# Second layer norm's full-precision rows for the ten in-loop tiles moved from the scalar engine to GpSimd, with the semaphore counts and guards adjusted

A Trainium2 kernel in raw Bass, reviewed for correctness before it was run.

## The reference

~~~python
import numpy as np
import jax
import jax.numpy as jnp
def _softmax(x, axis=-1):
    return jax.nn.softmax(x, axis=axis)
def _gelu(x):
    return jax.nn.gelu(x, approximate=True)
def _silu(x):
    return jax.nn.silu(x)
def _sigmoid(x):
    return jax.nn.sigmoid(x)
def _layernorm(x, axis=-1, eps=1e-05):
    m = jnp.mean(x, axis=axis, keepdims=True)
    v = jnp.var(x, axis=axis, keepdims=True)
    return (x - m) / jnp.sqrt(v + eps)
def _scatter_add(tgt, idx, src, axis=0):
    return tgt.at[idx].add(src)
def _segment_sum(src, seg, n):
    return jax.ops.segment_sum(src, seg, n)
kernel_name = 'mk_flamingo_gated_d1_seqx_r4_a3a7af'
def setup_inputs(seed: int=0):
    np.random.seed(seed)
    _w = jnp.asarray
    def _rec_inputs():
        import jax
        import jax.numpy as jnp
        _rk = jax.random.key(seed)
        x = 2.818e-05 + 1 * jax.random.normal(jax.random.fold_in(_rk, 1), (16, 256, 256), jnp.float32)
        _lenS = 256 - jax.random.randint(jax.random.fold_in(_rk, 7), (16,), 0, max(1, 256 // 4) + 1, jnp.int32)
        _lenS2 = 256 - jax.random.randint(jax.random.fold_in(_rk, 8), (16,), 0, max(1, 256 // 4) + 1, jnp.int32)
        _ctx_1024P = jax.random.normal(jax.random.fold_in(_rk, 11), (16, 16, 256), jnp.float32)
        _ctx_1024c = jax.random.dirichlet(jax.random.fold_in(_rk, 511), 0.3 * jnp.ones((16,), jnp.float32), (16, 256))
        _ctx_1024t = jnp.einsum('bsk,bkd->bsd', _ctx_1024c, _ctx_1024P)
        _ctx_1024t = _ctx_1024t * jax.lax.rsqrt(jnp.mean(jnp.square(_ctx_1024t)) + 1e-12) * 0.953939
        ctx_1024 = 7.22013e-05 + 1.00017 * (_ctx_1024t + 0.3 * jax.random.normal(jax.random.fold_in(_rk, 611), (16, 256, 256), jnp.float32))
        _g = jax.random.normal(jax.random.fold_in(_rk, 9001), (2, 1), jnp.float32)
        _g = jnp.sign(_g) * jnp.maximum(jnp.abs(_g), 1.0) + (_g == 0) * 1.0
        g_xattn = _g[0]
        g_ffn = _g[1]
        return (x, ctx_1024, g_xattn, g_ffn)
    x, ctx_1024, g_xattn, g_ffn = _rec_inputs()
    def _L0_xattn_setup():
        import jax, jax.numpy as jnp
        import numpy as np
        INPUT_SIZE = 256
        HIDDEN_SIZE = 256
        key = jax.random.key(seed)
        kq, kc, k1, k2, k3 = jax.random.split(key, 5)
        B, LQ, LC = (8, 256, 512)
        q = jax.random.normal(kq, (B, LQ, INPUT_SIZE), dtype=jnp.float32)
        c = jax.random.normal(kc, (B, LC, INPUT_SIZE), dtype=jnp.float32)
        s = 1.0 / np.sqrt(INPUT_SIZE)
        wq = jax.random.normal(k1, (INPUT_SIZE, HIDDEN_SIZE), dtype=jnp.float32) * s
        wk = jax.random.normal(k2, (INPUT_SIZE, HIDDEN_SIZE), dtype=jnp.float32) * s
        wv = jax.random.normal(k3, (INPUT_SIZE, HIDDEN_SIZE), dtype=jnp.float32) * s
        return {'q': q, 'c': c, 'wq': wq, 'wk': wk, 'wv': wv}
    _L0_xattn_all = _L0_xattn_setup()
    _L0_xattn_in = {k: v for k, v in _L0_xattn_all.items() if k in ('wq', 'wk', 'wv')}
    del _L0_xattn_all
    def _L0_ffn_setup():
        import jax, jax.numpy as jnp
        import numpy as np
        TOP_K = 2
        key = jax.random.key(seed)
        ks = jax.random.split(key, 5)
        B, S, D, H, E = (2, 512, 256, 704, 8)
        x = jax.random.normal(ks[0], (B, S, D), dtype=jnp.float32)
        Wg = jax.random.normal(ks[1], (E, D), dtype=jnp.float32) * 0.02
        W1 = jax.random.normal(ks[2], (E, H, D), dtype=jnp.float32) * 0.02
        W2 = jax.random.normal(ks[3], (E, H, D), dtype=jnp.float32) * 0.02
        W3 = jax.random.normal(ks[4], (E, D, H), dtype=jnp.float32) * 0.02
        return {'x': x, 'Wg': Wg, 'W1': W1, 'W2': W2, 'W3': W3}
    _L0_ffn_all = _L0_ffn_setup()
    _L0_ffn_in = {k: v for k, v in _L0_ffn_all.items() if k in ('Wg', 'W1', 'W2', 'W3')}
    del _L0_ffn_all
    return {'x': x, 'ctx_1024': ctx_1024, 'g_xattn': g_xattn, 'g_ffn': g_ffn, 'L0_xattn_wq': _L0_xattn_in['wq'], 'L0_xattn_wk': _L0_xattn_in['wk'], 'L0_xattn_wv': _L0_xattn_in['wv'], 'L0_ffn_Wg': _L0_ffn_in['Wg'], 'L0_ffn_W1': _L0_ffn_in['W1'], 'L0_ffn_W2': _L0_ffn_in['W2'], 'L0_ffn_W3': _L0_ffn_in['W3']}
def reference(x, ctx_1024, g_xattn, g_ffn, L0_xattn_wq, L0_xattn_wk, L0_xattn_wv, L0_ffn_Wg, L0_ffn_W1, L0_ffn_W2, L0_ffn_W3):
    import jax
    import jax.numpy as jnp
    def _L0_xattn_ref(q, c, wq, wk, wv):
        import jax, jax.numpy as jnp
        import numpy as np
        INPUT_SIZE = 256
        HIDDEN_SIZE = 256
        Q = jnp.einsum('bld,dh->blh', c, wq)
        K = jnp.einsum('bld,dh->blh', q, wk)
        V = jnp.einsum('bld,dh->blh', q, wv)
        attn = jnp.einsum('bch,bqh->bcq', Q, K)
        attn = jax.nn.softmax(attn, axis=2)
        out = jnp.einsum('bcq,bqh->bch', attn, V)
        return out
    def _L0_ffn_ref(x, Wg, W1, W2, W3):
        import jax, jax.numpy as jnp
        import numpy as np
        TOP_K = 2
        B, S, D = x.shape
        E = Wg.shape[0]
        xt = x.reshape(B * S, D)
        scores = xt @ Wg.T
        topk_scores, topk_idx = jax.lax.top_k(scores, TOP_K)
        gate = jax.nn.silu(jnp.einsum('td,ehd->teh', xt, W1))
        up = jnp.einsum('td,ehd->teh', xt, W2)
        y = jnp.einsum('teh,edh->ted', gate * up, W3)
        onehot = jax.nn.one_hot(topk_idx, E, dtype=x.dtype)
        w = jnp.einsum('tke,tk->te', onehot, topk_scores)
        out = jnp.einsum('te,ted->td', w, y)
        return out.reshape(B, S, D)
    x = x + jnp.tanh(g_xattn[0]) * _L0_xattn_ref(ctx_1024, _layernorm(x, axis=-1), L0_xattn_wq, L0_xattn_wk, L0_xattn_wv)
    x = x + jnp.tanh(g_ffn[0]) * _L0_ffn_ref(_layernorm(x, axis=-1), L0_ffn_Wg, L0_ffn_W1, L0_ffn_W2, L0_ffn_W3)
    return x
_drawn_inputs = setup_inputs
def setup_inputs(seed=0):
    import zlib
    import numpy as np
    out = dict(_drawn_inputs(seed))
    spreads = {}
    factors = {'L0_ffn_Wg': 5.229, 'L0_ffn_W1': 4.704, 'L0_ffn_W2': 4.632, 'L0_ffn_W3': 4.647}
    for name, (base, spread) in spreads.items():
        noise = np.random.default_rng([zlib.crc32(name.encode()), seed]).standard_normal(out[name].shape)
        drawn = base * np.exp(spread * noise) if base else spread * noise
        out[name] = jnp.asarray(drawn.astype(out[name].dtype))
    for name, factor in factors.items():
        out[name] = (out[name] * factor).astype(out[name].dtype)
    return out
~~~

## The kernel before

This version passed the check below.

Parts that the change does not touch are left out, as marked.

~~~python
from contextlib import ExitStack
import numpy as np
import concourse.bass as bass
from concourse import mybir
ALU = mybir.AluOpType
ACT = mybir.ActivationFunctionType
F32 = mybir.dt.float32
BF16 = mybir.dt.bfloat16
F16 = mybir.dt.float16
I32 = mybir.dt.int32
U32 = mybir.dt.uint32
AX_X = mybir.AxisListType.X
P = 128
EPS = 1e-5
TOP_K = 2
ONE = 1 << 23
XN_EXP = 11
def gated_cross_attention_and_experts(nc, x, ctxT, g_xattn, g_ffn, wqT, wkT, wv, WgT, W1T, W2T, W3T, out):
    B, S, D = x.shape
    E = WgT.shape[1]
    H = W3T.shape[0]
    T = B * S
    KD = D // P
    KT = S // P
    NT = T // P
    KF = H // P
    HL = H - KF * P
    KH = KF + 1
    KM = 2 * KF + 1
    HM = KF * P
    N2 = 2 * P
    HB = H // 2
    HEAD = 31
    ROW = D + 16
    W_AT, ID_AT = D, D + E
    RING = 10
    REGION = T + P
    MOE_TILES = (TOP_K * T + E * (P - 1)) // P
    BANK = 512
    ARENA = 6656
    COUNTED = 8
    COUNT_STEP = 13
    ROWS = 3
    PAIRS = 32
    SINGLES = MOE_TILES - 2 * PAIRS
    SLOTS = PAIRS + SINGLES
    EARLY = 8
    LATE_PAIRS = PAIRS - EARLY
    LATE = LATE_PAIRS + SINGLES
    AT_STEP = {2: 0, 3: 1, 5: 2, 6: 3, 8: 4, 9: 5, 11: 6, 12: 7, 14: 8, 15: 9}
    AT_PAIR = {0: 10, 1: 11, 2: 12, 3: 13, 4: 14, 5: 15}
    IN_STEPS = len(AT_STEP)
    STEP_OF = {m: n for n, m in AT_STEP.items()}
# ... lines 54 to 58 left out
    PARTS = [(0, 0), (1, 0), (0, 1)]
    CONSTS = 2
    UNROLL = 8
# ... lines 62 to 68 left out
    xs = nc.dram_tensor("rows_by_expert", (E * REGION, ROW), F32, kind="Internal").ap()
    with ExitStack() as ctx:
        def sb(name, shape, dt=F32):
            return ctx.enter_context(nc.sbuf_tensor(name, shape, dt))
        def sem(name):
            return ctx.enter_context(nc.semaphore(name))
        psum = ctx.enter_context(nc.psum_tensor("psum", [P, 8, BANK], F32))
        bank = [psum[:, i, :] for i in range(8)]
        arena = ctx.enter_context(nc.sbuf_tensor("arena", [P, ARENA], F32))
# ... lines 78 to 113 left out
        silu_first = sb("silu_first", [P, 2])
        xa = sb("xa", [P, RING * KT, D])
        xn2r = sb("xn2r", [P, ROWS, KT, ROW])
        xn2f = carve(0, [KT, D])
        ctx_s = carve(1024, [2, KD, S])
        stats = sb("stats", [P, 2, KT, 6])
        mv1 = sb("mv1", [P, 2, KT, 2])
        mv2 = sb("mv2", [P, 2, KT, 2])
        var_eps = sb("var_eps", [P, 2, 2 * KT])
        rstd = sb("rstd", [P, 2, 2 * KT])
        shift = sb("shift", [P, 2, KT])
        wq_mean = sb("wq_mean", [P, KD])
        x_t = carve(3072, [KD, S])
# ... lines 127 to 157 left out
        row_i = sb("row_i", [1, MOE_TILES], I32)
        def x_at(m):
            return KT * (m % RING)
        def spare_room(at, shape):
# ... lines 162 to 185 left out
        hid_p = [carve(3072 + KH * N2, [2 * H]).bitcast(F16),
                 w12_in[:].rearrange("p a c h -> p (a c h)")[:, 4 * D:4 * D + 2 * H].bitcast(F16)]
        xg = xa[:].rearrange("p t d -> p (t d)")[:, x_at(6) * D:x_at(6) * D + 4 * ROW].rearrange("p (k h d) -> p k h d", k=2, h=2)
        meta = xg[:, :, :, D:ROW]
        wsum = sb("wsum", [P, 8])
# ... lines 191 to 213 left out
        s_x2st = [sem(f"s_x2st{k}") for k in range(2)]
        s_xf = sem("s_xf")
        s_xh = sem("s_xh")
        s_shift = sem("s_shift")
        s_dummy = sem("s_dummy")
        s_x = [sem(f"s_x_{k}") for k in range(RING)]
# ... lines 220 to 224 left out
        s_ve = sem("s_ve")
        s_rstd = sem("s_rstd")
        s_xn2 = sem("s_xn2")
        s_t1 = sem("s_t1")
# ... lines 229 to 242 left out
        s_t2 = sem("s_t2")
        s_t2_copied = sem("s_t2_copied")
        s_rt = sem("s_rt")
        s_rcopy = sem("s_rcopy")
# ... lines 247 to 315 left out
        def live(m):
            return 0 <= m < B
        def half_of(m):
            return (STEP_OF[m] + 1) % 2 if m < IN_STEPS else (m + 1) % 2
        def rstd_made(m):
            return STEP_OF[m] + 1 if m < IN_STEPS else B + 1 + m - IN_STEPS
        def alone(m):
            return m >= IN_STEPS or STEP_OF[m] - 1 not in AT_STEP
        def take_experts(eng, held, expert, i, n):
            eng.load(held[UNROLL - n:], e_i[0:1, bass.ds(i, n)])
# ... lines 326 to 336 left out
        def _(sp):
            def load_x(m):
                if m >= RING:
                    sp.wait_ge(s_xn2, m - RING + 1)
                    sp.wait_ge(s_x2st[m % 2], 16 * ((m - RING) // 2 + 1))
                sp.dma_start(xa[:, x_at(m):x_at(m) + KT, :], x_v[m]).then_inc(s_x[m % RING], 16)
            def load_ctx(m):
                at_least(sp, s_v, m - 1)
# ... lines 345 to 363 left out
            sp.dma_start(wg_s[:], WgT.rearrange("(c p) e -> p c e", p=P)).then_inc(s_w, 16)
            with nc.allow_non_contiguous_dma(reason="one gate to every partition"):
                sp.dma_start(gates[:, 0:1], g_xattn.rearrange("(a n) -> a n", a=1).to_broadcast([P, 1])).then_inc(s_gate, 16)
                sp.dma_start(gates[:, 1:2], g_ffn.rearrange("(a n) -> a n", a=1).to_broadcast([P, 1])).then_inc(s_gate, 16)
            load_w12(0)
            load_ctx(1)
            load_x(2)
            sp.wait_ge(s_const, CONSTS)
            sp.dma_start(out[T:T + P, :], zrow[:, 0:D]).then_inc(s_dummy, 16)
            load_x(3)
            load_w3(0)
            load_w12(1)
            for m in range(B):
                if live(m + 4):
                    load_x(m + 4)
                if live(m + 2):
                    load_ctx(m + 2)
                    load_w12(m + 2)
                if m % 2 == 1 and live(m + 1):
                    load_w3((m + 1) // 2)
            sp.wait_ge(s_map, 1)
            for k in range(2):
                sp.wait_ge(s_scat[k], 16 * KT * TOP_K * ((COUNTED + 1 - k) // 2))
                sp.wait_ge(s_x2st[k], 16 * 4)
            pad_at = [sp.alloc_register(f"pad_at_{e}") for e in range(E)]
            def pads():
                sp.wait_ge(s_pad_at, 1)
                sp.load(pad_at, pad_i[0:1, :])
                for e in range(E):
                    at = sp.snap(pad_at[e], min_val=e * REGION, max_val=e * REGION + T)
                    sp.dma_start(xs[bass.ds(at, P), :], zrow[:]).then_inc(s_pad, 16)
            def all_rows():
                for k in range(2):
                    sp.wait_ge(s_scat[k], 16 * KT * TOP_K * (B // 2))
                sp.wait_ge(s_pad, 16 * E)
                sp.wait_ge(s_map, 2)
            def moe_step(i, j, k4, u, on):
                k = k4 % 2
                if i == -1:
                    sp.wait_ge(s_xn2, 9)
                    sp.wait_ge(s_x2st[0], 16 * 5)
                if i == EARLY - 2:
                    pads()
                    all_rows()
                if on(i + 2):
                    at_least(sp, s_id, i + 1)
                    for h, (t, _, _) in enumerate(tiles(i + 2, (k4 + 2) % 4)):
                        at = sp.value_load(row_i[0:1, bass.ds(t, 1)], min_val=0, max_val=E * REGION - P)
                        sp.dma_start(xg[:, k, h, :], xs[bass.ds(at, P), :]).then_inc(s_row[k], 16)
            over_slots(sp, moe_step)
            for k in range(2):
                sp.wait_ge(s_add[k], 16 * ((MOE_TILES + 1 - k) // 2))
        @block.gpsimd
        def _(pool):
            pool.memset(ident[:], 0.0).then_inc(s_pool, 1)
            pool.memset(ones[:], 1.0).then_inc(s_pool, 1)
            pool.memset(zrow[:], 0.0).then_inc(s_pool, 1)
            pool.memset(upto[:], 1.0).then_inc(s_pool, 1)
            pool.wait_ge(s_pool, 4)
            pool.affine_select(out=ident[:], in_=ident[:], compare_op=ALU.not_equal, fill=1.0, base=0,
                               pattern=[[-1, P]], channel_multiplier=1).then_inc(s_pool, 1)
            pool.affine_select(out=before[:], in_=ones[:], compare_op=ALU.is_gt, fill=0.0, base=0,
                               pattern=[[1, P]], channel_multiplier=-1)
            pool.affine_select(out=upto[:], in_=upto[:], compare_op=ALU.is_ge, fill=0.0, base=0,
                               pattern=[[1, E], [-1, E]], channel_multiplier=0)
            pool.iota(zrow[:, ID_AT:ID_AT + 1].bitcast(I32), [[0, 1]], base=T, channel_multiplier=1)
            pool.memset(neg_half[:], -0.5)
            pool.memset(ones_f[:], 1.0)
            pool.memset(seen[:], 0.0)
            pool.memset(done[:], 0.0)
            pool.memset(xn2r[:], 0.0)
            pool.memset(gap[:], float(E * REGION))
            pool.wait_ge(s_pool, 5)
            pool.tensor_copy(ident16[:], ident[:])
            pool.iota(token[:], [[P, NT]], base=0, channel_multiplier=1)
            pool.iota(iota_e[:], [[1, E]], base=0, channel_multiplier=0, allow_small_or_imprecise_dtypes=True)
            pool.iota(region_of[:], [[REGION, E]], base=0, channel_multiplier=0, allow_small_or_imprecise_dtypes=True)
            pool.iota(iota_t[:], [[1, LATE]], base=0, channel_multiplier=0).then_inc(s_const, CONSTS)
            def deviations(n):
                k = n % 2
                m = AT_STEP.get(n + 1, None)
                a = KT if m is None else 0
                pool.wait_ge(s_mv1, n + 2)
                at_least(pool, s_exp, n)
                if m is not None:
                    pool.wait_ge(s_mv2, m + 1)
                    old = max([0] + [AT_STEP[i] + 1 for i in AT_STEP if i <= n - 1])
                    at_least(pool, s_rcopy, old)
                    at_least(pool, s_xf, old)
                    pool.tensor_scalar(var_eps[:, k, 0:KT], mv2[:, m % 2, :, 1], EPS, 2.0 ** (-2 * XN_EXP), ALU.add, ALU.mult)
                pool.tensor_scalar(var_eps[:, k, KT:2 * KT], mv1[:, 1 - k, :, 1], EPS, None, ALU.add).then_inc(s_ve, 1)
                pool.wait_ge(s_ve, n + 2)
                pool.tensor_tensor(rstd[:, k, a:2 * KT], var_eps[:, k, a:2 * KT], neg_half[:, a:2 * KT], ALU.pow).then_inc(s_rstd, 1)
            def second_deviations(m):
                k = half_of(m)
                pool.wait_ge(s_mv2, m + 1)
                pool.wait_ge(s_rcopy, m - 1)
                pool.wait_ge(s_xf, m - 1)
                pool.tensor_scalar(var_eps[:, k, 0:KT], mv2[:, m % 2, :, 1], EPS, 2.0 ** (-2 * XN_EXP), ALU.add, ALU.mult).then_inc(s_ve, 1)
                pool.wait_ge(s_ve, rstd_made(m))
                pool.tensor_tensor(rstd[:, k, 0:KT], var_eps[:, k, 0:KT], neg_half[:, 0:KT], ALU.pow).then_inc(s_rstd, 1)
            def scatter(m):
                k = m % 2
                pool.wait_ge(s_slot, m + 1)
                pool.wait_ge(s_xn2, m + 1)
                for t in range(KT):
                    for c in range(TOP_K):
                        col = t * TOP_K + c
                        pool.indirect_dma_start(
                            out=xs[:, :], out_offset=bass.IndirectOffsetOnAxis(ap=slot_i[:, k, col:col + 1], axis=0),
                            in_=xn2r[:, m % ROWS, t, :], in_offset=None).then_inc(s_scat[k], 16)
            def low_rows(m):
                r = m % ROWS
                pool.wait_ge(s_xf, m + 1)
                pool.wait_ge(s_xh, m + 1)
                pool.tensor_copy(xn2r[:, r, :, ID_AT].bitcast(I32), token[:, KT * m:KT * m + KT])
                pool.tensor_tensor(xn2r[:, r, :, D // 2:D].bitcast(F16), xn2f,
                                   xn2r[:, r, :, 0:D // 2].bitcast(F16), ALU.subtract).then_inc(s_xn2, 1)
            for n in range(-1, B):
                if live(n + 1):
                    deviations(n)
                if n in AT_STEP:
                    low_rows(AT_STEP[n])
                if n - 1 in AT_STEP:
                    scatter(AT_STEP[n - 1])
            second_deviations(IN_STEPS)
            pool.wait_ge(s_dummy, 16)
            def add_rows(i, h):
                t, half, t8 = tiles(i, i % 4)[h]
                if t % 2 == 1:
                    pool.wait_ge(s_add[0], 16 * half + 16)
                elif t > 0:
                    pool.wait_ge(s_add[1], 16 * half)
                pool.wait_ge(s_y_copied, t + 1)
                pool.indirect_dma_start(
                    out=out[:, :], out_offset=bass.IndirectOffsetOnAxis(ap=id_s[:, t8:t8 + 1], axis=0),
                    in_=y_s[:, t8 % 4, :], in_offset=None, compute_op=ALU.add).then_inc(s_add[t % 2], 16)
            for i in range(SLOTS + 1):
                if i == 0:
                    scatter(IN_STEPS - 1)
                if i + 1 in AT_PAIR:
                    second_deviations(AT_PAIR[i + 1])
                if i == len(AT_PAIR):
                    scatter(B - 1)
                if i == 1:
                    for k in range(2):
                        pool.wait_ge(s_x2st[k], 16 * (B // 2))
                if i >= 2 and pair(i - 2):
                    add_rows(i - 2, 1)
                if i in range(1, len(AT_PAIR)):
                    scatter(AT_PAIR[i - 1])
                if i >= 1:
                    add_rows(i - 1, 0)
                if i in AT_PAIR:
                    low_rows(AT_PAIR[i])
        @block.scalar
        def _(act):
            act.wait_ge(s_qk, 1)
            act.activation(qk[:], z_ps, ACT.Copy).then_inc(s_qk_copied, 1)
            def gates_of_branches():
                act.wait_ge(s_gate, 32)
                act.activation(tanh_g[:], gates[:], ACT.Tanh).then_inc(s_tanh, 1)
                act.wait_ge(s_tanh, 1)
            def copy_probs(m):
                act.wait_ge(s_pt, m + 1)
                act.activation(probs_t, pt_ps, ACT.Copy).then_inc(s_pt_copied, 1)
            def norm_rows(m):
                act.wait_ge(s_shift, m + 1)
                at_least(act, s_xn2, m)
                for t in range(KT):
                    ins = act.activation(xn2f[:, t, :], xa[:, x_at(m) + t, :], ACT.Identity,
                                         scale=rstd[:, half_of(m), t:t + 1], bias=shift[:, m % 2, t:t + 1])
                ins.then_inc(s_xf, 1)
            def copy_rows(m, at=t2_ps):
                act.wait_ge(s_t2, m + 1)
                act.activation(x2_t, at, ACT.Copy).then_inc(s_t2_copied, 1)
            def store_rows(m):
                act.wait_ge(s_x2, m + 1)
                at_least(act, s_x2st[m % 2], 16 * (m // 2))
                act.dma_start(out_v[m], xa[:, x_at(m):x_at(m) + KT, :]).then_inc(s_x2st[m % 2], 16)
            def exponents(m):
                k = m % 2
                act.wait_ge(s_max, m + 1)
                for t in range(KT):
                    ins = act.activation(probs[:, t, :], sc_ps[:, t, :], ACT.Exp, bias=nbias[:, k, t:t + 1],
                                         scale=rstd[:, 1 - k, KT + t:KT + t + 1], accum_out=sums[:, k, t:t + 1])
                ins.then_inc(s_exp, 1)
            def high3(e):
                act.activation(w3[0][:, :, e * D:(e + 1) * D], w3_in[:], ACT.Copy,
                               scale=w_scale[:, 1:2].bitcast(F32)).then_inc(s_hi3, 1)
            def squares(u):
                e = u // 2
                act.wait_ge(s_w12[u % 2], (1 + u % 2) * (16 * e + 16))
                at_least(act, s_ssq, u)
                ins = act.activation(w12[0][:, :, u * H:(u + 1) * H].bitcast(BF16), w12_in[:, u % 2], ACT.Square,
                                     accum_out=ssq[:, 0:1])
                if u % 2 == 1:
                    act.wait_ge(s_w3, 48 * e + 48)
                    ins = act.activation(w3[0][:, :, e * D:(e + 1) * D].bitcast(BF16), w3_in[:], ACT.Square,
                                         accum_out=ssq[:, 1:2])
                ins.then_inc(s_sq, 1)
            def copy_turned(i, k):
                n = N2 if pair(i) else P
                act.wait_ge(s_xt, i + 1)
                act.activation(xg_t[:, k, :, :, 0:n], xt_ps[:, :, :, 0:n], ACT.Copy).then_inc(s_xgt, 1)
            for n in range(-1, B):
                k, e = n % 2, n // 2
                if n == 0:
                    gates_of_branches()
                if live(n):
                    act.wait_ge(s_z, n + 1)
                    act.activation(z_s, z_ps, ACT.Copy).then_inc(s_z_copied, 1)
                    act.wait_ge(s_v, n + 1)
                    act.activation(v_s[:, k], v_ps, ACT.Copy, scale=tanh_g[:, 0:1]).then_inc(s_v_copied, 1)
                if n in AT_STEP:
                    copy_rows(AT_STEP[n])
                if live(n - 1):
                    copy_probs(n - 1)
                if n in AT_STEP:
                    norm_rows(AT_STEP[n])
                if live(n - 2):
                    store_rows(n - 2)
                if n == B - 1:
                    copy_turned(0, 0)
                if live(n):
                    act.wait_ge(s_scale, n + 1)
                    act.activation(w12[0][:, :, n * H:(n + 1) * H], w12_in[:, k], ACT.Copy,
                                   scale=w_scale[:, 0:1].bitcast(F32)).then_inc(s_hi12, 1)
                    exponents(n)
                if live(n + 1):
                    act.wait_ge(s_t1, n + 2)
                    act.activation(x_t, t1_ps, ACT.Copy).then_inc(s_t1_copied, 1)
                if live(n) and k == 1 and n < B - 1:
                    high3(e)
                if live(n + 1):
                    squares(n + 1)
            held = [act.alloc_register(f"expert_{u}") for u in range(UNROLL)]
            expert = {}
            def gate(i, u):
                act.wait_ge(s_g, i + 1)
                at_least(act, s_hmul, i)
                if pair(i):
                    act.activation(act_g[HL:P, KF * N2:KH * N2], gl_ps, ACT.Silu,
                                   scale=w_unscale[0:HL, 0, bass.ds(expert[u], 1)].bitcast(F32))
                    act.activation(act_g[:, 0:KF * N2], g_ps, ACT.Silu,
                                   scale=w_unscale[:, 0, bass.ds(expert[u], 1)].bitcast(F32)).then_inc(s_silu, 1)
                else:
                    act.activation(act_g[:, 0:H].rearrange("p (b h) -> p b h", b=2), g1_ps, ACT.Silu,
                                   scale=w_unscale[:, 0, bass.ds(expert[u], 1)].bitcast(F32)).then_inc(s_silu, 1)
            def high(i, k):
                if pair(i):
                    act.wait_ge(s_hmul, i + 1)
                    act.activation(hid_p[k][:, 0:KH * N2], hid, ACT.Copy).then_inc(s_hi, 1)
                else:
                    act.wait_ge(s_ht, i - PAIRS + 1)
                    act.activation(hid_p[k][:, 0:KH * P], ht_ps, ACT.Copy).then_inc(s_hi, 1)
            def copy_product(i, k4, h):
                t, half, t8 = tiles(i, k4)[h]
                act.wait_ge(s_y, t + 1)
                act.wait_ge(s_wsum, i + 1)
                if t >= 4:
                    act.wait_ge(s_add[t8 % 2], 16 * (half - 1))
                act.activation(y_s[:, t8 % 4, :], y_ps[t8 % 2], ACT.Copy, scale=wsum[:, t8:t8 + 1]).then_inc(s_y_copied, 1)
            def moe_step(i, j, k4, u, on):
# ... lines 628 to 638 left out
                if at in AT_PAIR:
                    norm_rows(AT_PAIR[at])
                    copy_rows(AT_PAIR[at], x10_ps)
                if i >= 0 and on(i + 1):
# ... lines 643 to 655 left out
        def _(pe):
# ... lines 657 to 690 left out
            def turn_rows(m, to=t2_ps):
                pe.wait_ge(s_x2, m + 1)
                at_least(pe, s_t2_copied, m)
                turn(to, xa[:, x_at(m):x_at(m) + KT, :], KT, KD).then_inc(s_t2, 1)
            def router(m):
                pe.wait_ge(s_t2_copied, m + 1)
                at_least(pe, s_rcopy, m)
                at_least(pe, s_place, m - (not alone(m)))
                if m < IN_STEPS:
                    pe.wait_ge(s_half, STEP_OF[m] + 1)
                pe.wait_ge(s_wg, 1)
# ... lines 702 to 729 left out
            for n in range(-1, B):
# ... lines 731 to 767 left out
                if live(n + 1):
                    m = n + 1
                    pe.wait_ge(s_x[m % RING], 16 * (m // RING) + 16)
                    at_least(pe, s_t1_copied, m)
                    turn(t1_ps, xa[:, x_at(m):x_at(m) + KT, :], KT, KD).then_inc(s_t1, 1)
            pe.wait_ge(s_map, 1)
            def to_hidden(chunks, e, k):
# ... lines 775 to 814 left out
            def moe_step(i, j, k4, u, on):
# ... lines 816 to 840 left out
                if at == 0:
                    rank(IN_STEPS - 1)
                if at - 1 in AT_PAIR and at > 0:
                    rank(AT_PAIR[at - 1])
# ... lines 845 to 874 left out
        def _(dve):
# ... lines 876 to 884 left out
                for c in range(KD):
                    ins = dve.scalar_tensor_tensor(out=wg_c[:, c, :], in0=wg_sum_ps, scalar=-1.0 / D, in1=wg_s[:, c, :],
                                                   op0=ALU.mult, op1=ALU.add)
                ins.then_inc(s_wg, 1)
            def lo12(u):
                e, k = u // 2, u % 2
                dve.wait_ge(s_hi12, u + 1)
                for c in range(KD):
                    ins = dve.scalar_tensor_tensor(out=w12[1][:, c, u * H:(u + 1) * H], in0=w12_in[:, k, c],
                                                   scalar=w_scale[:, 0:1].bitcast(F32), in1=w12[0][:, c, u * H:(u + 1) * H],
                                                   op0=ALU.mult, op1=ALU.subtract)
                ins.then_inc(s_lo12, 1)
            def lo3(e):
                dve.wait_ge(s_hi3, e + 1)
                dve.scalar_tensor_tensor(out=w3[1][:, :, e * D:(e + 1) * D], in0=w3_in[:], scalar=w_scale[:, 1:2].bitcast(F32),
                                         in1=w3[0][:, :, e * D:(e + 1) * D], op0=ALU.mult, op1=ALU.subtract).then_inc(s_lo3, 1)
            def centre():
                dve.wait_ge(s_wq, 16)
                dve.tensor_reduce(wq_mean[:], wq_t, AX_X, ALU.add).then_inc(s_centred, 1)
                dve.wait_ge(s_centred, 1)
                dve.tensor_scalar(wq_mean[:], wq_mean[:], 1.0 / D, None, ALU.mult).then_inc(s_centred, 1)
                dve.wait_ge(s_centred, 2)
                for c in range(KD):
                    ins = dve.tensor_scalar(wq_t[:, c, :], wq_t[:, c, :], wq_mean[:, c:c + 1], None, ALU.subtract)
                ins.then_inc(s_centred, 1)
            def first_moments(m):
                k = m % 2
                dve.wait_ge(s_x[m % RING], 16 * (m // RING) + 16)
                at_least(dve, s_mv1, m)
                for t in range(KT):
                    ins = dve.bn_stats(stats[:, 0, t, :], xa[:, x_at(m) + t, :])
                ins.then_inc(s_st1, 1)
                dve.wait_ge(s_st1, m + 1)
                at_least(dve, s_rstd, m - 1)
                for t in range(KT):
                    ins = dve.bn_aggr(mv1[:, k, t, :], stats[:, 0, t, :])
                ins.then_inc(s_mv1, 1)
            def high_rows(m):
                k = m % 2
                h = half_of(m)
                dve.wait_ge(s_rstd, rstd_made(m))
                dve.scalar_tensor_tensor(out=shift[:, k, :], in0=mv2[:, k, :, 0], scalar=-1.0, in1=rstd[:, h, 0:KT],
                                         op0=ALU.mult, op1=ALU.mult).then_inc(s_shift, 1)
                if m >= ROWS:
                    dve.wait_ge(s_scat[(m - ROWS) % 2], 16 * KT * TOP_K * ((m - ROWS) // 2 + 1))
                for t in range(KT):
                    ins = dve.tensor_scalar(xn2r[:, m % ROWS, t, 0:D // 2].bitcast(F16), xa[:, x_at(m) + t, :], mv2[:, k, t, 0:1],
                                            rstd[:, h, t:t + 1], ALU.subtract, ALU.mult)
                ins.then_inc(s_xh, 1)
            def slots(m):
                k = m % 2
                dve.wait_ge(s_rank, m + 1)
                dve.tensor_tensor(place[:], rank_ps.rearrange("p (t e) -> p t e", t=KT),
                                  region_of[:].unsqueeze(1).to_broadcast([P, KT, E]), ALU.add).then_inc(s_place, 1)
                dve.wait_ge(s_place, m + 1)
                dve.tensor_tensor(placed[:], hot[:], place[:].unsqueeze(2).to_broadcast([P, KT, TOP_K, E]),
                                  ALU.mult).then_inc(s_placed, 1)
                dve.wait_ge(s_placed, m + 1)
                at_least(dve, s_scat[k], 16 * KT * TOP_K * (m // 2))
                with nc.allow_low_precision(reason="whole numbers below 2 ** 24"):
                    dve.tensor_reduce(slot_i[:, k, :], placed[:].rearrange("p t c e -> p (t c) e"), AX_X,
                                      ALU.add).then_inc(s_slot, 1)
            def maxima(m):
                dve.wait_ge(s_sc, m + 1)
                dve.tensor_reduce(nmax[:], sc_ps, AX_X, ALU.max, negate=True).then_inc(s_raw, 1)
                dve.wait_ge(s_raw, m + 1)
                dve.wait_ge(s_rstd, m + 1)
                dve.tensor_tensor(nbias[:, m % 2, :], nmax[:], rstd[:, 1 - m % 2, KT:2 * KT], ALU.mult).then_inc(s_max, 1)
            def residual(m):
                dve.wait_ge(s_exp, m + 1)
                dve.reciprocal(rsum[:], sums[:, m % 2, :]).then_inc(s_rsum, 1)
                dve.wait_ge(s_rsum, m + 1)
                dve.wait_ge(s_pv, m + 1)
                for t in range(KT):
                    x2 = xa[:, x_at(m) + t, :]
                    ins = dve.scalar_tensor_tensor(out=x2, in0=o_ps[:, t, :], scalar=rsum[:, t:t + 1], in1=x2,
                                                   op0=ALU.mult, op1=ALU.add)
                ins.then_inc(s_x2, 1)
            def second_moments(m):
                dve.wait_ge(s_x2, m + 1)
                at_least(dve, s_mv2, m)
                for t in range(KT):
                    ins = dve.bn_stats(stats[:, 1, t, :], xa[:, x_at(m) + t, :])
                ins.then_inc(s_st2, 1)
                dve.wait_ge(s_st2, m + 1)
                for t in range(KT):
                    ins = dve.bn_aggr(mv2[:, m % 2, t, :], stats[:, 1, t, :])
                ins.then_inc(s_mv2, 1)
            def choose(m):
                k = m % 2
                dve.wait_ge(s_rt, m + 1)
                for t in range(KT):
                    ins = dve.max(top8[:, t, :], rt_ps[:, t * E:(t + 1) * E])
                ins.then_inc(s_top, 1)
                dve.wait_ge(s_top, m + 1)
                for t in range(KT):
                    ins = dve.max_index(idx8[:, t, :], top8[:, t, :], rt_ps[:, t * E:(t + 1) * E])
                ins.then_inc(s_idx, 1)
                dve.wait_ge(s_idx, m + 1)
                dve.tensor_tensor(hot[:], idx8[:, :, 0:TOP_K].unsqueeze(3).to_broadcast([P, KT, TOP_K, E]),
                                  iota_e[:].unsqueeze(1).unsqueeze(1).to_broadcast([P, KT, TOP_K, E]),
                                  ALU.is_equal).then_inc(s_hot, 1)
                dve.wait_ge(s_hot, m + 1)
                at_least(dve, s_rank, m)
                dve.tensor_tensor(mask[:], hot[:, :, 0, :], hot[:, :, 1, :], ALU.add).then_inc(s_mask, 1)
                dve.wait_ge(s_mask, m + 1)
                at_least(dve, s_seen, m)
                dve.tensor_tensor(seen[:, k, 1, :], seen[:, k, 0, :], mask[:, 0, :], ALU.add).then_inc(s_seen1, 1)
                dve.wait_ge(s_rstd, rstd_made(m))
                for t in range(KT):
                    ins = dve.scalar_tensor_tensor(out=xn2r[:, m % ROWS, t, W_AT:W_AT + E], in0=rt_ps[:, t * E:(t + 1) * E],
                                                   scalar=rstd[:, half_of(m), t:t + 1], in1=mask[:, t, :], op0=ALU.mult, op1=ALU.mult)
                ins.then_inc(s_rcopy, 1)
                dve.wait_ge(s_seen1, m + 1)
                dve.tensor_tensor(seen[:, 1 - k, 0, :], seen[:, k, 1, :], mask[:, 1, :], ALU.add).then_inc(s_seen, 1)
            def units():
                dve.wait_ge(s_half, B)
                dve.wait_ge(s_tanh, 1)
                unscale(w_unscale[:, 0:2, :], halves[:, 0:2, :], XN_EXP)
                unscale(w_unscale[:, 2, :], halves[:, 2, :], XN_EXP)
                dve.tensor_scalar(h_unit[:, 0, :], halves[:, 0, :], -float(ONE), float((203 - HEAD) * ONE), ALU.mult, ALU.add)
                link(dve.tensor_scalar(h_unit[:, 1, :], halves[:, 0, :], float(ONE), float((51 + HEAD) * ONE), ALU.mult, ALU.add))
                link(dve.tensor_tensor(unscale_y[:], w_unscale[:, 1, :].bitcast(F32), w_unscale[:, 2, :].bitcast(F32), ALU.mult))
# ... lines 1008 to 1014 left out
            def full_pairs():
# ... lines 1016 to 1031 left out
                dve.tensor_scalar(early_rows[:, :, 1], early_row, float(P), None, ALU.add).then_inc(s_map, 1)
                link(dve.tensor_tensor(done[:], ends[:, 0:E], ntile[:], ALU.subtract))
                dve.tensor_scalar(done[:], done[:], float(EARLY), None, ALU.min)
                link(dve.tensor_scalar(ends[:, 0:E], ends[:, 0:E], float(EARLY), None, ALU.min))
                link(dve.tensor_tensor(done[:], ends[:, 0:E], done[:], ALU.subtract))
            def pads():
                dve.tensor_tensor(pad_f[:], cnt_ps[0:1], region_of[0:1, :], ALU.add)
# ... lines 1039 to 1046 left out
                link(dve.tensor_scalar(length[:, 0:E], half_of_left[:], 2.0, None, ALU.mult))
                link(dve.tensor_tensor(length[:, E:2 * E], left[:], length[:, 0:E], ALU.subtract))
            def other_slots():
                dve.scalar_tensor_tensor(out=begin[:, 0:E], in0=done[:], scalar=float(N2), in1=region_of[0:1, :], op0=ALU.mult, op1=ALU.add)
# ... lines 1051 to 1056 left out
                link(dve.tensor_reduce(ends[:], late_upto, AX_X, ALU.add))
                dve.tensor_tensor(gap[:, 0:2 * E - 1], begin[:, 1:2 * E], begin[:, 0:2 * E - 1], ALU.subtract)
                dve.tensor_scalar(real_pairs[:], ends[:, E - 1:E], 0.5, None, ALU.mult)
                link(dve.tensor_scalar(ends[:, E:2 * E], ends[:, E:2 * E], ends[:, E - 1:E], None, ALU.add))
# ... lines 1061 to 1063 left out
                dve.tensor_scalar(late_dead, late_slot[:, 0:LATE_PAIRS], real_pairs[:, 0:1], float(E * REGION), ALU.is_ge, ALU.mult)
                link(dve.tensor_scalar(late_over, late_slot, real_pairs[:, 0:1], 0.0, ALU.subtract, ALU.max))
                link(dve.tensor_tensor(late_at, late_tile, late_over, ALU.subtract))
                link(dve.tensor_tensor(late_past, ends[:].unsqueeze(1).to_broadcast([1, LATE, 2 * E]),
                                       late_at.unsqueeze(2).to_broadcast([1, LATE, 2 * E]), ALU.is_le))
# ... lines 1069 to 1071 left out
                link(dve.tensor_reduce(late_row, late_past, AX_X, ALU.add))
                dve.tensor_tensor(late_e, late_e, late_over, ALU.subtract)
                link(dve.scalar_tensor_tensor(out=late_row, in0=late_at, scalar=float(P), in1=late_row, op0=ALU.mult, op1=ALU.add))
                late_rows = row_i[:, 2 * EARLY:2 * PAIRS].rearrange("p (n h) -> p n h", h=2)
# ... lines 1076 to 1082 left out
            for n in range(-2, B):
# ... lines 1084 to 1117 left out
                if n == COUNT_STEP:
                    full_pairs()
            second_moments(IN_STEPS)
            lo3(E - 1)
            held = [dve.alloc_register(f"expert_{u}") for u in range(UNROLL)]
# ... lines 1123 to 1154 left out
            def low(i, k):
                n = N2 if pair(i) else P
                full = hid if pair(i) else ht_ps
                dve.wait_ge(s_hi, i + 1)
                dve.tensor_tensor(hid_p[k][0:HL, KF * n:KH * n], full[HL:P, KF * n:KH * n], hid_p[k][HL:P, KF * n:KH * n], ALU.subtract)
                dve.tensor_tensor(hid_p[k][:, KH * n:KM * n], full[:, 0:KF * n], hid_p[k][:, 0:KF * n], ALU.subtract).then_inc(s_lo, 1)
            def moe_step(i, j, k4, u, on):
                k = k4 % 2
# ... lines 1163 to 1170 left out
                if on(i):
# ... lines 1172 to 1174 left out
                    if at == 0:
                        residual(B - 1)
                        slots(IN_STEPS - 1)
                    if chosen:
                        if AT_PAIR[at - 1] == B - 1:
# ... lines 1180 to 1189 left out
def kernel(x, ctx_1024, g_xattn, g_ffn, L0_xattn_wq, L0_xattn_wk, L0_xattn_wv, L0_ffn_Wg, L0_ffn_W1, L0_ffn_W2, L0_ffn_W3):
# ... lines 1191 to 1208 left out
    for name, a in laid.items():
        a = np.ascontiguousarray(a)
        arrays[f"in_{name}"] = a
        args.append(nc.dram_tensor(f"in_{name}", a.shape, mybir.dt.from_np(a.dtype), kind="ExternalInput").ap())
    args.append(nc.dram_tensor("out_0", (x.shape[0] * x.shape[1] + P, x.shape[2]), F32, kind="ExternalOutput").ap())
# ... lines 1214 to 1217 left out
~~~

## The change

The change takes the in-loop `norm_rows` work off the scalar engine. For tiles 0 to 9, GpSimd now computes `(x - mean) * rstd` into `xn2f` in `rows_in_step`, directly before `low_rows` consumes it. Tiles 10 to 15 keep the scalar-engine form with `shift`, so `s_shift` is now counted from `IN_STEPS`. Two waits are added: `s_xf` in `second_moments`, for the new read of `mv2` in `rows_in_step`, and `s_t2_copied` before the second `xg` load, for an ordering that the scalar engine's program order used to supply.

~~~diff
--- before.py
+++ after.py
@@ -401,8 +401,9 @@
                 k = k4 % 2
                 if i == -1:
                     sp.wait_ge(s_xn2, 9)
                     sp.wait_ge(s_x2st[0], 16 * 5)
+                    sp.wait_ge(s_t2_copied, 9)
                 if i == EARLY - 2:
                     pads()
                     all_rows()
                 if on(i + 2):
@@ -471,8 +472,14 @@
                         col = t * TOP_K + c
                         pool.indirect_dma_start(
                             out=xs[:, :], out_offset=bass.IndirectOffsetOnAxis(ap=slot_i[:, k, col:col + 1], axis=0),
                             in_=xn2r[:, m % ROWS, t, :], in_offset=None).then_inc(s_scat[k], 16)
+            def rows_in_step(m):
+                pool.wait_ge(s_rstd, rstd_made(m))
+                for t in range(KT):
+                    ins = pool.tensor_scalar(xn2f[:, t, :], xa[:, x_at(m) + t, :], mv2[:, m % 2, t, 0:1],
+                                             rstd[:, half_of(m), t:t + 1], ALU.subtract, ALU.mult)
+                ins.then_inc(s_xf, 1)
             def low_rows(m):
                 r = m % ROWS
                 pool.wait_ge(s_xf, m + 1)
                 pool.wait_ge(s_xh, m + 1)
@@ -482,8 +489,9 @@
             for n in range(-1, B):
                 if live(n + 1):
                     deviations(n)
                 if n in AT_STEP:
+                    rows_in_step(AT_STEP[n])
                     low_rows(AT_STEP[n])
                 if n - 1 in AT_STEP:
                     scatter(AT_STEP[n - 1])
             second_deviations(IN_STEPS)
@@ -527,9 +535,9 @@
             def copy_probs(m):
                 act.wait_ge(s_pt, m + 1)
                 act.activation(probs_t, pt_ps, ACT.Copy).then_inc(s_pt_copied, 1)
             def norm_rows(m):
-                act.wait_ge(s_shift, m + 1)
+                act.wait_ge(s_shift, m - IN_STEPS + 1)
                 at_least(act, s_xn2, m)
                 for t in range(KT):
                     ins = act.activation(xn2f[:, t, :], xa[:, x_at(m) + t, :], ACT.Identity,
                                          scale=rstd[:, half_of(m), t:t + 1], bias=shift[:, m % 2, t:t + 1])
@@ -578,10 +586,8 @@
                 if n in AT_STEP:
                     copy_rows(AT_STEP[n])
                 if live(n - 1):
                     copy_probs(n - 1)
-                if n in AT_STEP:
-                    norm_rows(AT_STEP[n])
                 if live(n - 2):
                     store_rows(n - 2)
                 if n == B - 1:
                     copy_turned(0, 0)
@@ -922,10 +928,11 @@
             def high_rows(m):
                 k = m % 2
                 h = half_of(m)
                 dve.wait_ge(s_rstd, rstd_made(m))
-                dve.scalar_tensor_tensor(out=shift[:, k, :], in0=mv2[:, k, :, 0], scalar=-1.0, in1=rstd[:, h, 0:KT],
-                                         op0=ALU.mult, op1=ALU.mult).then_inc(s_shift, 1)
+                if m >= IN_STEPS:
+                    dve.scalar_tensor_tensor(out=shift[:, k, :], in0=mv2[:, k, :, 0], scalar=-1.0, in1=rstd[:, h, 0:KT],
+                                             op0=ALU.mult, op1=ALU.mult).then_inc(s_shift, 1)
                 if m >= ROWS:
                     dve.wait_ge(s_scat[(m - ROWS) % 2], 16 * KT * TOP_K * ((m - ROWS) // 2 + 1))
                 for t in range(KT):
                     ins = dve.tensor_scalar(xn2r[:, m % ROWS, t, 0:D // 2].bitcast(F16), xa[:, x_at(m) + t, :], mv2[:, k, t, 0:1],
@@ -962,8 +969,9 @@
                 ins.then_inc(s_x2, 1)
             def second_moments(m):
                 dve.wait_ge(s_x2, m + 1)
                 at_least(dve, s_mv2, m)
+                at_least(dve, s_xf, m - 1)
                 for t in range(KT):
                     ins = dve.bn_stats(stats[:, 1, t, :], xa[:, x_at(m) + t, :])
                 ins.then_inc(s_st2, 1)
                 dve.wait_ge(s_st2, m + 1)
~~~

## The check

The check is the build for the chip, then a run in the instruction-level simulator with its race detector on. The run must end, and the outputs must be finite and agree with the reference within bounds. The ways it can end:

A. it passes
B. a data race: two accesses to the same memory (SBUF, PSUM or DRAM) that nothing orders, a PSUM bank conflict among them
C. a semaphore race: a wait that different increments can meet, or an increment or clear that is not ordered with a wait and can change what the wait sees
D. deadlock or hang: instructions wait on each other for ever, whether the build finds the cycle, the simulator stops, or the run times out
E. NaN or inf turns up in an output or on the way
F. wrong values: finite, but they differ from the reference by more than the check allows
G. a read of memory that was never written or still holds another tile's data, or an access out of bounds
H. the build refuses the kernel: no space, an operand or instruction that the hardware rules do not allow, or a check of the builder such as low-precision accumulation
I. the chip stops the program with an error

## The review, before the run

**Inputs of `rows_in_step(m)`.**
- `rstd`: `rstd_made(m)` is `STEP_OF[m] + 1`, and `deviations(n)` brings `s_rstd` to n + 2. The wait therefore names `deviations(STEP_OF[m] - 1)`, which wrote this half.
- `deviations(n)`, which runs just before, writes half n % 2. The rows read half (n + 1) % 2.
- `mv2` and the residual in `xa`: the pool already waited `s_mv2 >= m + 1` in that earlier `deviations`, and DVE makes the moments after the residual. Safe.

**Reuse of `mv2`.** GpSimd's read of the means in `rows_in_step` is new. `second_moments(m)` overwrites `mv2[:, m % 2]`, last read for tile m - 2. `at_least(dve, s_xf, m - 1)` means exactly that tile's rows are done.

**Deadlock on that wait.**
- `rows_in_step(m - 2)` comes straight after `deviations(n')`, with n' = `STEP_OF[m - 2]`. DVE needs that same `deviations` for `maxima(n' + 1)`.
- `second_moments(m)` should sit near step `STEP_OF[m] - 1` = n' + 2, so the producer is earlier.
- In the expert phase, `second_moments(12)` needs `norm_rows(10)`. `second_deviations(12)` already needed it through `s_xf >= 11`. The DVE step body is hidden, so a small doubt remains.

**`s_xf` with two producers.** The pool makes increments 1 to 10 and ACT makes 11 to 16. `norm_rows(10)` waits `at_least(act, s_xn2, 10)`, which follows `low_rows(9)` and hence the tenth pool increment. No wait can be met by the wrong increment.

**`s_shift`.** DVE increments it only for m >= 10, and ACT waits m - 9. Tile 10 needs 1 and tile 15 needs 6, which matches. A `shift` half is rewritten for tile m only after `second_deviations(m)` saw `s_xf >= m - 1`.

**`xn2f`.**
- Read after write: `low_rows` waits `s_xf >= m + 1`.
- Write after read: for steps 3 to 14, `deviations(n)` waits on its own later `s_ve`, so the previous `low_rows` has finished.
- At n = 15, `live(16)` is false and no `deviations` runs. `rows_in_step(9)` waits only `s_rstd >= 16`, which predates `low_rows(8)`. The overwrite of `xn2f` then rests on GpSimd program order alone.
- Both instructions touch the same partitions. By the Trainium skill's GPSIMD page, each core serves its own 16 partitions and takes the next instruction after finishing its share, so the old reads come first. A detector demanding a semaphore even here would report it. This is the place that deserves the least trust; `at_least(pool, s_xn2, m)` would close it.

**Orderings formerly implied by ACT.** `s_xf` used to imply `copy_rows(m)`, hence that PE had finished `turn_rows(m)` on `xa`.
- `xg` starts at slot 6 and spans 4 × 272 = 1088 floats: slots 6 and 7, and 64 floats of slot 8.
- The first half (544 floats) touches only tiles 6 and 7. The `s_scat` wait covers these, since a scatter needs ranks and so the router.
- The second half touches tile 8. The new `sp.wait_ge(s_t2_copied, 9)` covers it.
- `load_x(j + 10)` reuses slot j. SP issues `load_w12(j + 7)` before it, and reuse of `w12_in` needs tile j + 5's high and low parts. ACT makes that high part after `copy_rows` for every step up to j + 5. `STEP_OF[j]` for j = 0..5 is 2, 3, 5, 6, 8, 9, against 5 to 10, so the turns are done. The guard inside `load_w12` is hidden, but the earlier version needs it.

**Early use of the arena.** The pool's first `xn2f` write follows `s_mv2 >= 1`, which follows `exponents(0)` on ACT, after `s_qk`. Set-up data at that address would be consumed.

**Build and numerics.** The operands are `[P, 1]` fp32 pointers, as in the DVE instruction in `high_rows`, and nothing is in PSUM. `(x - mean) * rstd` is the same formula DVE uses for the high part, so `low_rows` subtracts a consistent value.

Chances: A 0.70, B 0.15, C 0.02, D 0.05, E 0.01, F 0.02, G 0.01, H 0.03, I 0.01.

Forecast: A

## The result

The version failed with a data race.

~~~text
RaceCondition: Single-core race (core 0)
WRITE(arena) without proper synchronization with prior op READ(arena) which is Pool instruction #134, but this WRITE is only synchronized with Pool instructions through #132.
Prior Instruction I-1604 :  PL TensorTensor out=[dt.float16@xn2r_set+2432:[[3264, 128], [544, 2], [1, 256]]] in=[dt.float32@arena_set:[[6656, 128], [1, 512]], dt.float16@xn2r_set+2176:[[3264, 128], [544, 2], [1, 256]]] op=AluOpType.subtract  update:S[s_xn2]++1
Current Instruction I-1606 :  PL TensorScalarPtr wait:S[s_rstd]>=16 out=[dt.float32@arena_set:[[6656, 128], [1, 256]]] in=[dt.float32@xa_set+4608:[[5120, 128], [1, 256]], dt.float32@mv2_set+4:[[8, 128], [1, 1]], dt.float32@rstd_set:[[8, 128], [1, 1]]] op0=AluOpType.subtract reverse0=False op1=AluOpType.mult reverse1=False apply_transpose=False is_tensor_scalar_addr=False is_scalar_tensor_tensor=False is_tensor_tensor_scan=False negate_second_output=False 
~~~

## The repair

A later version passed the same check. Against the failing version:

~~~diff
--- before.py
+++ after.py
@@ -469,18 +469,19 @@
                 pool.wait_ge(s_xn2, m + 1)
                 for t in range(KT):
                     for c in range(TOP_K):
                         col = t * TOP_K + c
                         pool.indirect_dma_start(
                             out=xs[:, :], out_offset=bass.IndirectOffsetOnAxis(ap=slot_i[:, k, col:col + 1], axis=0),
                             in_=xn2r[:, m % ROWS, t, :], in_offset=None).then_inc(s_scat[k], 16)
             def rows_in_step(m):
                 pool.wait_ge(s_rstd, rstd_made(m))
+                at_least(pool, s_xn2, m)
                 for t in range(KT):
                     ins = pool.tensor_scalar(xn2f[:, t, :], xa[:, x_at(m) + t, :], mv2[:, m % 2, t, 0:1],
                                              rstd[:, half_of(m), t:t + 1], ALU.subtract, ALU.mult)
                 ins.then_inc(s_xf, 1)
             def low_rows(m):
                 r = m % ROWS
                 pool.wait_ge(s_xf, m + 1)
                 pool.wait_ge(s_xh, m + 1)
                 pool.tensor_copy(xn2r[:, r, :, ID_AT].bitcast(I32), token[:, KT * m:KT * m + KT])
~~~

## Why

The fault is a same-engine write after read on `xn2f` that no semaphore orders. `xn2f` is `carve(0, [KT, D])`, the first 512 floats of `arena`. The new `rows_in_step` writes it on GpSimd, and the last instruction of `low_rows` reads it on GpSimd.

**Which trips the message names**
- The prior read is the subtract in `low_rows`. Its fp16 operand starts at `xn2r_set+2176`. One ring slot is KT * ROW = 544 floats, or 1088 fp16 elements, so this is slot 2 and m % 3 = 2.
- The write reads `xa_set+4608`. 4608 / 256 = 18 = `x_at(9)`, so it is `rows_in_step(9)` with t = 0.
- Its `S[s_rstd]>=16` is `rstd_made(9)`: `STEP_OF[9]` + 1 = 15 + 1.
- The last `low_rows` before it in Pool's order is `low_rows(8)`, and 8 % 3 = 2 agrees.

**Order of events on Pool**
1. Trip n = 14 runs `deviations(14)`, which brings `s_rstd` to 16. It then runs `rows_in_step(8)` and `low_rows(8)`. No scatter follows, because 13 is not in `AT_STEP`.
2. Trip n = 15 skips `deviations`, because `live(16)` is false.
3. `rows_in_step(9)` comes next. Its only wait, `pool.wait_ge(s_rstd, rstd_made(m))`, is met by an increment made before `low_rows(8)` began.
4. `scatter(8)`, whose `pool.wait_ge(s_xn2, m + 1)` would have covered the read, is issued only after `low_rows(9)`.

Pool's latest knowledge of its own progress at that point is the `s_xf` increment that `low_rows(8)` waited for, on the last `tensor_scalar` of `rows_in_step(8)`. After it come the `tensor_copy` and the subtract. That fits "only synchronized with Pool instructions through #132" against a read at #134, though the numbering of the two between is inferred.

Earlier trips escape by accident. For n = 3 to 14, `deviations(n)` issues an instruction that increments `s_ve`, then runs `pool.wait_ge(s_ve, n + 2)`. That instruction comes after the previous `low_rows`, and the detector reported none of those trips.

The change lost the guard in the move. `norm_rows` holds `at_least(act, s_xn2, m)`. `rows_in_step` took over its work without that line.

**The repair**

It is the one added line, `at_least(pool, s_xn2, m)`. For m = 9 it waits for `s_xn2` to reach 9. The ninth increment is on the subtract of `low_rows(8)`, the very read in the message, so the wait fires on that read's completion. This is a real ordering of the two accesses. It cannot block for ever, since the incrementing instruction stands earlier in Pool's own stream. On the other trips it repeats what `deviations` already gives.

The other lines of the change play no part in this race: the `s_shift` recount, the `s_t2_copied` wait and the `s_xf` wait in `second_moments`. The version that passed leaves them as they are. Whether each of those added waits is needed is not settled by these runs.

## On a chip

Probably only the checker objects. By the Trainium skill's GPSIMD page, each core handles its own 16 partitions and starts the next instruction after finishing its share of the last one, and here the read and the write cover the same 128 partitions. That page gives no explicit promise for a write after a read on one core, and no run on a chip is shown.

## The review in hindsight

The review found the exact place and the exact line that later repaired it, yet forecast A with 0.70 and gave B only 0.15. The step that went wrong is letting "Both instructions touch the same partitions" and its conclusion "so the old reads come first", which may well hold on the chip, decide the forecast for the check. It argued from how the chip's cores behave, while the check is a race detector that wants a semaphore. It stated that possibility and then did not settle it.

The code could have shifted the weight. In `first_moments`, `at_least(dve, s_mv1, m)` makes DVE wait for its own `bn_aggr`, which reads `stats[:, 0]`, before its own `bn_stats` overwrites it. That is a same-engine write after read on the same partitions, fenced by a semaphore. `at_least(dve, s_mv2, m)` in `second_moments` does the same. On Pool, `pool.wait_ge(s_ve, n + 2)` fences one instruction from the next over the same 128 partitions.

Such fences in a kernel that passed the check suggest, without proving it, that program order is not counted. The one trip without a fence, n = 15, was therefore the likeliest place to fail. The trip count itself was right, and the other orderings it judged safe held in the version that passed.

## What to carry to other kernels

When work moves onto the engine that already consumes its output, carry over every wait that guarded buffer reuse. In this run the race detector did not take program order on GpSimd as an ordering between a read and a later overwrite. Then check the first and last trips of the loop, where a conditional call that happened to supply the wait is skipped. Same-engine waits already in the kernel hint at what the check may demand.
